# A change to a kernel

A Trainium2 kernel in Tile for eight cores. Each change is traced through the code before it is run; then its result is given, and at the end why.

## The inputs

From the reference program:

~~~python
kernel_name = 'mk_seq_postln_d1_jaxref_r4_5de41b'
~~~

The reference program's inputs, by name, type and shape, before any split over the cores:

~~~text
L0_attn_embedded: bfloat16 [8, 512, 256]
L0_attn_Wq: bfloat16 [256, 256]
L0_attn_bq: bfloat16 [256]
L0_attn_Wk: bfloat16 [256, 256]
L0_attn_bk: bfloat16 [256]
L0_attn_Wv: bfloat16 [256, 256]
L0_attn_bv: bfloat16 [256]
L0_attn_gamma: bfloat16 [256]
L0_attn_beta: bfloat16 [256]
L0_ffn_w1_w: bfloat16 [1024, 256]
L0_ffn_w1_s: bfloat16 [1024]
L0_ffn_w2_w: bfloat16 [1024, 256]
L0_ffn_w2_s: bfloat16 [1024]
L0_ffn_h1_w: bfloat16 [1024, 1024]
L0_ffn_h1_s: bfloat16 [1024]
L0_ffn_h2_w: bfloat16 [1024, 1024]
L0_ffn_h2_s: bfloat16 [1024]
L0_ffn_w3_w: bfloat16 [256, 1024]
L0_ffn_w3_s: bfloat16 [256]
~~~

## The kernel

This version passes the check below.

~~~python
import concourse.bass as bass
from concourse import mybir
from concourse.masks import make_identity
BF = mybir.dt.bfloat16
F32 = mybir.dt.float32
ACT = mybir.ActivationFunctionType
ALU = mybir.AluOpType
AX = mybir.AxisListType
def input_shard_spec():
    return {"L0_attn_embedded": (("core_a", "core_b", "hbm"), None, None)}
def kernel(tc, ins, outs):
    nc = tc.nc
    out = outs[0]
    x_d = ins["L0_attn_embedded"][0]
    SC = 1.0 / float(512.0 ** 0.5)
    EPS = 1e-5
    from contextlib import ExitStack
    with ExitStack() as es:
        cp = es.enter_context(tc.sbuf_pool(name="consts", bufs=1))
        wp = es.enter_context(tc.sbuf_pool(name="weights", bufs=1))
        ap_ = es.enter_context(tc.sbuf_pool(name="acts", bufs=1))
        pp = es.enter_context(tc.sbuf_pool(name="probs", bufs=4))
        tp = es.enter_context(tc.sbuf_pool(name="tmp", bufs=2))
        ps_s = es.enter_context(tc.psum_pool(name="ps_s", bufs=3))
        ps_t = es.enter_context(tc.psum_pool(name="ps_t", bufs=3))
        ps_a = es.enter_context(tc.psum_pool(name="ps_a", bufs=1))
        ps_m = es.enter_context(tc.psum_pool(name="ps_m", bufs=1))
        ET = mybir.EngineType
        es.enter_context(tc.manual_schedule(engines={ET.PE, ET.Activation, ET.DVE, ET.Pool, ET.SP}))
        wz = cp.tile([128, 512], BF, name="wz")
        nc.vector.memset(wz[:], 0.0)
        def warm(n=1):
            wm = ps_m.tile([128, 256], F32, name="mm")
            for _ in range(n):
                nc.tensor.matmul(wm[:], wz[:, 0:128], wz[:, 0:256], start=True, stop=True)
        warm(18)
        wqP = wp.tile([128, 2, 16, 32], BF, name="wqP")
        wkP = wp.tile([128, 2, 16, 32], BF, name="wkP")
        nc.gpsimd.memset(wqP[:], 0.0)
        nc.vector.memset(wkP[:], 0.0)
        def wload(name, d, rows, cols):
            t = wp.tile([128, cols // 128, rows], BF, name=name)
            nc.sync.dma_start_transpose(out=t[:], in_=d)
            return t
        xT = wload("xT", x_d, 512, 256)
        wqT = wload("wqT", ins["L0_attn_Wq"][:, :], 256, 256)
        wkT = wload("wkT", ins["L0_attn_Wk"][:, :], 256, 256)
        wvT = wload("wvT", ins["L0_attn_Wv"][:, :], 256, 256)
        w1T = wload("w1T", ins["L0_ffn_w1_w"][:, :], 1024, 256)
        w2T = wload("w2T", ins["L0_ffn_w2_w"][:, :], 1024, 256)
        h1T = wload("h1T", ins["L0_ffn_h1_w"][:, :], 1024, 1024)
        h2T = wload("h2T", ins["L0_ffn_h2_w"][:, :], 1024, 1024)
        w3T = wload("w3T", ins["L0_ffn_w3_w"][:, :], 256, 1024)
        brow = cp.tile([1, 2, 16, 32], BF, name="brow")
        nc.vector.memset(brow[:], 0.0)
        nc.vector.memset(brow[:, 1, :, 16:17], 1.0)
        nc.scalar.dma_start(out=brow[:, 0, :, 0:16], in_=ins["L0_attn_bq"][:].rearrange("(o h d) -> o h d", o=1, d=16))
        nc.scalar.dma_start(out=brow[:, 1, :, 0:16], in_=ins["L0_attn_bk"][:].rearrange("(o h d) -> o h d", o=1, d=16))
        bvr = cp.tile([1, 256], BF, name="bvr")
        nc.scalar.dma_start(out=bvr[:], in_=ins["L0_attn_bv"][:].rearrange("(o c) -> o c", o=1))
        or1 = cp.tile([1, 128], BF, name="or1")
        nc.vector.memset(or1[:], 1.0)
        x_sb = ap_.tile([128, 4, 256], BF, name="x_sb")
        scr = cp.tile([16, 128], BF, name="scr")
        s1r = cp.tile([128, 1024], BF, name="s1r")
        s2r = cp.tile([128, 1024], BF, name="s2r")
        gam = cp.tile([128, 256], BF, name="gam")
        bet = cp.tile([128, 256], BF, name="bet")
        w3s = cp.tile([128, 256], BF, name="w3s")
        ident = cp.tile([128, 128], BF, name="ident")
        make_identity(nc, ident[:])
        one1 = cp.tile([1, 1], BF, name="one1")
        nc.vector.memset(one1[:], 1.0)
        mps = [cp.tile([128, 4, 32], BF, name="mpad%d" % i) for i in range(4)]
        for m_ in mps:
            nc.vector.memset(m_[:], 0.0)
        vone = cp.tile([128, 32], BF, name="vone")
        nc.vector.memset(vone[:], 0.0)
        nc.vector.memset(vone[:, 16:17], 1.0)
        mhalf = cp.tile([128, 1], F32, name="mhalf")
        nc.vector.memset(mhalf[:], -0.5)
        def padw(P_, T_, eng):
            o, i = P_[:, :, :, 0:16], T_[:].rearrange("p a (h d) -> p a h d", d=16)
            if eng is nc.scalar:
                eng.copy(o, i)
            else:
                eng.tensor_copy(o, i)
        bps = ps_m.tile([128, 8], F32, name="mm")
        for j in range(2):
            for g in range(4):
                nc.tensor.matmul(bps[:, 4 * j + g:4 * j + g + 1],
                                 brow[:, j, 4 * g:4 * g + 4, :].rearrange("p h d -> p (h d)"), one1[:],
                                 start=True, stop=True)
        bcol = cp.tile([128, 8], F32, name="bcol")
        nc.vector.tensor_copy(bcol[:], bps[:])
        scol = cp.tile([128, 16], F32, name="scol")
        def mk_scol():
            sps = ps_m.tile([128, 16], BF, name="mm")
            nc.tensor.transpose(sps[:], scr[:], ident[0:16, 0:16])
            nc.vector.tensor_copy(scol[:], sps[:])
        qT = ap_.tile([128, 4, 512], BF, name="qT")
        kT = ap_.tile([128, 4, 512], BF, name="kT")
        qA = ap_.tile([128, 4, 512], BF, name="qA")
        vF = ap_.tile([128, 4, 16, 32], BF, name="vF")
        vZ = ap_.tile([128, 4, 16, 32], BF, name="vZ")
        nc.gpsimd.memset(vF[:], 0.0)
        nc.gpsimd.memset(vF[:, :, :, 16:17], 1.0)
        nc.gpsimd.memset(vZ[:], 0.0)
        nc.gpsimd.dma_start(out=x_sb[:], in_=x_d.rearrange("(t p) c -> p t c", p=128))
        nc.gpsimd.dma_start(out=s1r[:], in_=ins["L0_ffn_w1_s"][:].partition_broadcast(128))
        nc.gpsimd.dma_start(out=s2r[:], in_=ins["L0_ffn_w2_s"][:].partition_broadcast(128))
        for i, n in enumerate(["h1_s", "h2_s"]):
            nc.gpsimd.dma_start(out=scr[8 * i:8 * i + 8, :], in_=ins["L0_ffn_" + n][:].rearrange("(a b) -> a b", b=128))
        nc.gpsimd.dma_start(out=gam[:], in_=ins["L0_attn_gamma"][:].partition_broadcast(128))
        nc.gpsimd.dma_start(out=bet[:], in_=ins["L0_attn_beta"][:].partition_broadcast(128))
        nc.gpsimd.dma_start(out=w3s[:], in_=ins["L0_ffn_w3_s"][:].partition_broadcast(128))
        def proj_qk(dst, wP, j, g, pool, nm, eng):
            p = pool.tile([128, 512], F32, name=nm)
            for a in range(2):
                nc.tensor.matmul(p[:], wP[:, a, 4 * g:4 * g + 4, :].rearrange("p h d -> p (h d)"), xT[:, a, :],
                                 start=(a == 0), stop=(a == 1))
            bias = bcol[:, 4 * j + g:4 * j + g + 1]
            if eng is nc.scalar:
                nc.scalar.activation(dst[:, g, :], p[:], ACT.Identity, bias=bias)
            else:
                nc.vector.tensor_scalar(out=dst[:, g, :], in0=p[:], scalar1=bias, scalar2=None, op0=ALU.add)
        def proj_half(dst, wP, j, g, f):
            c = slice(256 * f, 256 * f + 256)
            p = ps_t.tile([128, 256], F32, name="st")
            for a in range(2):
                nc.tensor.matmul(p[:], wP[:, a, 4 * g:4 * g + 4, :].rearrange("p h d -> p (h d)"), xT[:, a, c],
                                 start=(a == 0), stop=(a == 1))
            nc.scalar.activation(dst[:, g, c], p[:], ACT.Identity, bias=bcol[:, 4 * j + g:4 * j + g + 1])
        def proj_v(kt):
            p = ps_t.tile([128, 256], F32, name="st")
            for a in range(2):
                nc.tensor.matmul(p[:], xT[:, a, kt * 128:(kt + 1) * 128], wvT[:, a, :], start=(a == 0), stop=False)
            nc.tensor.matmul(p[:], or1[:], bvr[:], start=False, stop=True)
            nc.scalar.copy(vF[:, kt, :, 0:16], p[:].rearrange("p (h d) -> p h d", d=16))
            nc.gpsimd.tensor_copy(vZ[:, kt, :, 0:16], vF[:, kt, :, 0:16])
        def s_head(u, hh):
            g, qt = divmod(u, 4)
            r = slice(32 * hh, 32 * hh + 32)
            s = ps_s.tile([128, 512], F32, name="s")
            nc.tensor.matmul(s[:], qT[r, g, qt * 128:(qt + 1) * 128], kT[r, g, :], start=True, stop=True)
            nc.vector.tensor_reduce(out=mps[u % 4][:, hh, 16:17], in_=s[:], axis=AX.X, op=ALU.max, negate=True)
        def q_part(u):
            g, qt = divmod(u, 4)
            c = slice(qt * 128, qt * 128 + 128)
            p = ps_m.tile([128, 128], F32, name="mm")
            nc.tensor.matmul(p[:], mps[u % 4][:].rearrange("p h d -> p (h d)"), ident[:], start=True, stop=False)
            nc.tensor.matmul(p[:], ident[:], qT[:, g, c], start=False, stop=True)
            nc.scalar.copy(qA[:, g, c], p[:])
        avs = [None] * 4
        Ps = {}
        def t_head(u, hh):
            g, qt = divmod(u, 4)
            c = slice(qt * 128, qt * 128 + 128)
            if hh == 0:
                Ps[u] = pp.tile([128, 4, 4, 128], BF, name="P")
            r = slice(32 * hh, 32 * hh + 32)
            st = ps_t.tile([128, 4, 128], F32, name="st")
            for kt in range(4):
                nc.tensor.matmul(st[:, kt, :], kT[r, g, kt * 128:(kt + 1) * 128], qA[r, g, c], start=True, stop=True)
            nc.scalar.activation(Ps[u][:, hh], st[:], ACT.Exp, scale=SC)
        def quad(si, u, hs):
            tiles = []
            for i in si:
                uu, hh = divmod(i, 4)
                g, qt = divmod(uu, 4)
                r = slice(32 * hh, 32 * hh + 32)
                s_ = ps_s.tile([128, 512], F32, name="s")
                nc.tensor.matmul(s_[:], qT[r, g, qt * 128:(qt + 1) * 128], kT[r, g, :], start=True, stop=True)
                tiles.append((uu, hh, s_))
            if hs:
                g, qt = divmod(u, 4)
                c = slice(qt * 128, qt * 128 + 128)
                if hs[0] == 0:
                    Ps[u] = pp.tile([128, 4, 4, 128], BF, name="P")
                sts = [ps_t.tile([128, 4, 128], F32, name="st") for _ in hs]
                for kt in range(4):
                    for hh, st in zip(hs, sts):
                        r = slice(32 * hh, 32 * hh + 32)
                        nc.tensor.matmul(st[:, kt, :], kT[r, g, kt * 128:(kt + 1) * 128], qA[r, g, c], start=True, stop=True)
                for hh, st in zip(hs, sts):
                    nc.scalar.activation(Ps[u][:, hh], st[:], ACT.Exp, scale=SC)
            for uu, hh, s_ in tiles:
                nc.vector.tensor_reduce(out=mps[uu % 4][:, hh, 16:17], in_=s_[:], axis=AX.X, op=ALU.max, negate=True)
        Pms = {}
        def mask(u):
            g, qt = divmod(u, 4)
            Pms[u] = pp.tile([128, 4, 128], BF, name="Pm")
            nc.gpsimd.affine_select(out=Pms[u][:], in_=Ps[u][:, :, qt, :], pattern=[[0, 4], [-1, 128]],
                                    compare_op=ALU.is_ge, fill=0.0, base=0, channel_multiplier=1)
        def av_part(u):
            g, qt = divmod(u, 4)
            if qt == 0:
                avs[g] = ps_a.tile([128, 512], F32, name="av")
            av = avs[g]
            c = slice(qt * 128, qt * 128 + 128)
            P, Pm = Ps.pop(u), Pms.pop(u)
            mms = [(kt, "F" if kt > qt else "1", False) for kt in range(4)] + [(qt, "Z", True)]
            for n, (kt, w, masked) in enumerate(mms):
                for hh in range(4):
                    r = slice(32 * hh, 32 * hh + 32)
                    W = vone[:] if w == "1" else (vF if w == "F" else vZ)[:, kt, 4 * g + hh, :]
                    nc.tensor.matmul(av[r, c], W, Pm[:, hh, :] if masked else P[:, hh, kt, :],
                                     start=(n == 0), stop=(n == 4), skip_group_check=True)
        x1 = ap_.tile([128, 4, 256], BF, name="x1")
        x1T = ap_.tile([128, 2, 512], BF, name="x1T")
        xb = ap_.tile([128, 4, 256], F32, name="xb")
        def stats(src):
            st6 = tp.tile([128, 6], F32, name="st6")
            mv = tp.tile([128, 2], F32, name="mv")
            rs = tp.tile([128, 1], F32, name="rs")
            nc.vector.bn_stats(st6[:], src)
            nc.vector.bn_aggr(mv[:], st6[:])
            nc.vector.tensor_scalar(out=rs[:], in0=mv[:, 1:2], scalar1=EPS, scalar2=None, op0=ALU.add)
            nc.gpsimd.tensor_tensor(out=rs[:], in0=rs[:], in1=mhalf[:], op=ALU.pow)
            return mv, rs
        def z_steps(g):
            fast = g in (1, 3)
            T = {}
            def tr():
                T["zt"] = tp.tile([128, 16, 32], F32, name="zt")
                nc.vector.transpose(out=T["zt"][:], in_=avs[g][:].rearrange("p (t j) -> p j t", j=16))
            def rec():
                T["rd"] = tp.tile([128, 16, 1], F32, name="rd")
                nc.vector.reciprocal(T["rd"][:], T["zt"][:, :, 16:17])
            eng = nc.vector if fast else nc.gpsimd
            def mul():
                T["y"] = tp.tile([128, 16, 16], F32, name="y")
                eng.tensor_tensor(out=T["y"][:], in0=T["zt"][:, :, 0:16], in1=T["rd"][:].to_broadcast([128, 16, 16]), op=ALU.mult)
                T["yf"] = T["y"][:].rearrange("p j d -> p (j d)")
            def add():
                eng.tensor_tensor(out=T["yf"], in0=T["yf"], in1=x_sb[:, g, :], op=ALU.add)
            def mkstats(key, nm):
                def bn():
                    T["st6"] = tp.tile([128, 6], F32, name="st6")
                    nc.vector.bn_stats(T["st6"][:], T[key])
                def agg():
                    T["mv"] = tp.tile([128, 2], F32, name="mv")
                    nc.vector.bn_aggr(T["mv"][:], T["st6"][:])
                def rs():
                    T["rs"] = tp.tile([128, 1], F32, name="rs")
                    nc.vector.tensor_scalar(out=T["rs"][:], in0=T["mv"][:, 1:2], scalar1=EPS, scalar2=None, op0=ALU.add)
                    nc.gpsimd.tensor_tensor(out=T["rs"][:], in0=T["rs"][:], in1=mhalf[:], op=ALU.pow)
                def nmr():
                    T["nm"] = tp.tile([128, 1], F32, name="nm")
                    nc.vector.scalar_tensor_tensor(out=T["nm"][:], in0=T["mv"][:, 0:1], scalar=-1.0, in1=T["rs"][:],
                                                   op0=ALU.mult, op1=ALU.mult)
                return [bn, agg, rs] + ([nmr] if nm else [])
            def yn():
                T["yn"] = tp.tile([128, 256], F32, name="yn")
                T["ynf"] = T["yn"][:]
            def n1f():
                yn()
                nc.vector.scalar_tensor_tensor(out=T["ynf"], in0=T["yf"], scalar=T["mv"][:, 0:1], in1=gam[:],
                                               op0=ALU.subtract, op1=ALU.mult)
            def n2f():
                nc.vector.scalar_tensor_tensor(out=T["ynf"], in0=T["ynf"], scalar=T["rs"][:], in1=xb[:, g, :],
                                               op0=ALU.mult, op1=ALU.add)
            def n3f():
                nc.vector.tensor_scalar(out=x1[:, g, :], in0=T["ynf"], scalar1=T["mv"][:, 0:1], scalar2=T["rs"][:],
                                        op0=ALU.subtract, op1=ALU.mult)
            def n1s():
                yn()
                nc.scalar.activation(T["ynf"], T["yf"], ACT.Identity, bias=T["nm"][:], scale=T["rs"][:])
            def n2s():
                nc.gpsimd.tensor_tensor(out=T["ynf"], in0=T["ynf"], in1=gam[:], op=ALU.mult)
                nc.gpsimd.tensor_tensor(out=T["ynf"], in0=T["ynf"], in1=xb[:, g, :], op=ALU.add)
            def n3s():
                nc.scalar.activation(x1[:, g, :], T["ynf"], ACT.Identity, bias=T["nm"][:], scale=T["rs"][:])
            def pt():
                T["p"] = ps_m.tile([128, 2, 128], BF, name="mm")
                for a in range(2):
                    nc.tensor.transpose(T["p"][:, a, :], x1[:, g, a * 128:(a + 1) * 128], ident[:])
            def cp_():
                nc.scalar.copy(x1T[:, :, g * 128:(g + 1) * 128], T["p"][:])
            def nop():
                pass
            N = [nop]
            if fast:
                return ([tr, rec, mul, add] + mkstats("yf", False) + N + [n1f, n2f] + mkstats("ynf", False) + N * 2
                        + [n3f] + N * 3 + [pt, cp_])
            return ([tr, rec, mul, add] + N * 3 + mkstats("yf", True)[:3] + N + mkstats("yf", True)[3:] + N + [n1s, n2s] + N * 4
                    + mkstats("ynf", True)[:3] + N + mkstats("ynf", True)[3:] + N + [n3s] + N * 4 + [pt, cp_])
        hA = ap_.tile([128, 8, 512], BF, name="hA")
        hB = ap_.tile([128, 8, 512], BF, name="hB")
        mine = ap_.tile([128, 4, 256], BF, name="mine")
        w1S = wp.tile([128, 2, 1024], BF, name="w1S")
        w2S = wp.tile([128, 2, 1024], BF, name="w2S")
        def l1(tk, ots, pool, nm):
            w = tk.stop - tk.start
            n = len(ots)
            T = {}
            def mm():
                T["ab"] = pool.tile([128, 2, n, w], F32, name=nm)
                for j, W in enumerate((w1S, w2S)):
                    for i, ot in enumerate(ots):
                        for a in range(2):
                            nc.tensor.matmul(T["ab"][:, j, i, :], W[:, a, ot * 128:ot * 128 + 128], x1T[:, a, tk],
                                             start=(a == 0), stop=(a == 1))
            def act():
                T["t"] = tp.tile([128, n, w], F32, name="si", bufs=3)
                nc.scalar.activation(T["t"][:], T["ab"][:, 0], ACT.Tanh, scale=0.5)
                T["b"] = tp.tile([128, n, w], BF, name="sb", bufs=3)
                nc.scalar.activation(T["b"][:], T["ab"][:, 1], ACT.Copy, scale=0.5)
            def dve():
                T["u"] = tp.tile([128, n, w], BF, name="su", bufs=3)
                nc.vector.scalar_tensor_tensor(out=T["u"][:], in0=T["t"][:], scalar=1.0, in1=T["ab"][:, 0],
                                               op0=ALU.add, op1=ALU.mult)
            def pool_():
                nc.gpsimd.tensor_tensor(out=hA[:, ots[0]:ots[0] + n, tk], in0=T["u"][:], in1=T["b"][:], op=ALU.mult)
            return [mm, act, dve, pool_]
        def hid(f, src, W, dst, so, o2):
            tk = slice(f * 256, f * 256 + 256)
            p = ps_t.tile([128, 2, 256], F32, name="st")
            for i in range(2):
                ot = 2 * o2 + i
                for k in range(8):
                    nc.tensor.matmul(p[:, i, :], W[:, k, ot * 128:ot * 128 + 128], src[:, k, tk], start=(k == 0), stop=(k == 7))
            for i in range(2):
                ot = 2 * o2 + i
                nc.scalar.activation(dst[:, ot, tk], p[:, i, :], ACT.Gelu, scale=scol[:, so + ot:so + ot + 1])
        w3S = wp.tile([128, 8, 256], BF, name="w3S")
        def w3_mm(o, g, ks):
            if ks[0] == 0:
                nc.tensor.matmul(o[:], ident[:], x1[:, g, :], start=True, stop=False)
            for k in ks:
                nc.tensor.matmul(o[:], hA[:, k, g * 128:g * 128 + 128], w3S[:, k, :], start=False, stop=(k == 7))
        def w3_fin(os_, gs):
            st6 = [tp.tile([128, 6], F32, name="st6") for _ in gs]
            mv = [tp.tile([128, 2], F32, name="mv") for _ in gs]
            rs = [tp.tile([128, 1], F32, name="rs") for _ in gs]
            R = range(len(gs))
            for i in R:
                nc.vector.bn_stats(st6[i][:], os_[i][:])
            for i in R:
                nc.vector.bn_aggr(mv[i][:], st6[i][:])
            for i in R:
                nc.vector.tensor_scalar(out=rs[i][:], in0=mv[i][:, 1:2], scalar1=EPS, scalar2=None, op0=ALU.add)
            for i in R:
                nc.gpsimd.tensor_tensor(out=rs[i][:], in0=rs[i][:], in1=mhalf[:], op=ALU.pow)
            for i in R:
                nc.vector.tensor_scalar(out=mine[:, gs[i], :], in0=os_[i][:], scalar1=mv[i][:, 0:1], scalar2=rs[i][:],
                                        op0=ALU.subtract, op1=ALU.mult)
        every = ap_.tile([128, 8, 4, 256], BF, name="every")
        def send(g0, n):
            dst = every[:, :, g0:g0 + n, :]
            with tc.collective(replica_groups=[list(range(8))], shared_outs=[dst], sems=1) as cc:
                (recv,) = cc.sems
                cc.remote_dma_broadcast_einops(dst.rearrange("p r t c -> p r (t c)"),
                                               mine[:, g0:g0 + n, :].rearrange("p t c -> p (t c)"),
                                               remote_sem=recv, repeat="R p f -> S p R f")
                cc.wait_inc(recv, 16, acquire=[dst])
            for g in range(g0, g0 + n):
                nc.sync.dma_start(out=out[:, 128 * g:128 * g + 128, :].rearrange("r p c -> p r c"), in_=every[:, :, g, :])
        padw(wqP, wqT, nc.vector)
        padw(wkP, wkT, nc.scalar)
        proj_qk(qT, wqP, 0, 0, ps_s, "s", nc.scalar)
        proj_qk(kT, wkP, 1, 0, ps_t, "st", nc.vector)
        for hh in range(4):
            s_head(0, hh)
        proj_v(0)
        for hh in range(4):
            s_head(1, hh)
            if hh == 1:
                q_part(0)
                proj_v(1)
        s_head(2, 0)
        s_head(2, 1)
        later = [[] for _ in range(64 + 40)]
        for i, kt in ((0, 2), (2, 3)):
            later[i].append(lambda kt=kt: proj_v(kt))
        for i, g, d in ((1, 1, 1), (10, 2, 3), (24, 3, 3)):
            for n in range(4):
                dst, wP, j, f = (kT, wkP, 1, n) if n < 2 else (qT, wqP, 0, n - 2)
                later[i + d * n].append(lambda dst=dst, wP=wP, j=j, g=g, f=f: proj_half(dst, wP, j, g, f))
        later[22].append(mk_scol)
        for q in range(16):
            j, a, hf = q // 8, (q // 4) % 2, q % 4
            later[8 + 2 * q].append(lambda j=j, a=a, c=slice(256 * hf, 256 * hf + 256): nc.gpsimd.tensor_tensor(
                out=(w1S, w2S)[j][:, a, c], in0=(w1T, w2T)[j][:, a, c], in1=(s1r, s2r)[j][:, c], op=ALU.mult))
        for g in range(4):
            later[12 * g].append(lambda g=g: nc.gpsimd.tensor_tensor(
                out=xb[:, g, :], in0=x_sb[:, g, :], in1=bet[:], op=ALU.add))
        def fold3(k):
            nc.gpsimd.tensor_tensor(out=w3S[:, k, :], in0=w3T[:, k, :], in1=w3s[:], op=ALU.mult)
        zend = []
        for g in range(4):
            base = 4 * (4 * g + 5)
            st = z_steps(g)
            if (base + len(st) - 2) % 4 == 3:
                st.insert(-2, lambda: None)
            for i, f in enumerate(st):
                later[base + i].append(f)
            zend.append(base + i)
        for g in range(2):
            for p in range(4):
                for i, f in enumerate(l1(slice(128 * g, 128 * g + 128), [2 * p, 2 * p + 1], ps_s, "s")):
                    later[max(54, zend[g] + 4) + 2 * p + i].append(f)
        assert len(later) > max(zend)
        for u in range(18):
            for d in range(2):
                i0 = 4 * u + 2 * d + 10
                quad([i for i in (i0, i0 + 1) if i < 64], u, [2 * d, 2 * d + 1] if u < 16 else [])
                if d == 0 and u + 1 < 16:
                    q_part(u + 1)
                if d == 1 and u < 16:
                    mask(u)
                if d == 1 and 1 <= u <= 16:
                    av_part(u - 1)
                for f in later[4 * u + 2 * d] + later[4 * u + 2 * d + 1]:
                    f()
        last = zend[1] + 4 + 6 + 3 + 1
        for l in later[72:last]:
            for f in l:
                f()
        fl = [f for l in later[max(last, 72):] for f in l]
        def nxt(n):
            for _ in range(n):
                if fl:
                    fl.pop(0)()
        def l1b(o2):
            A, B = [l1(slice(256, 512), [2 * o2 + i], ps_s, "s") for i in range(2)]
            for a, b in zip(A, B):
                a()
                b()
        for o2 in range(4):
            hid(0, hA, h1T, hB, 0, o2)
            nxt(5 if o2 < 3 else 99)
        for k in range(8):
            fold3(k)
        l1b(0)
        for o2 in range(4):
            hid(0, hB, h2T, hA, 8, o2)
            if o2 < 3:
                l1b(o2 + 1)
        hid(1, hA, h1T, hB, 0, 0)
        oA = [ps_s.tile([128, 256], F32, name="s") for _ in range(2)]
        for t in range(2):
            w3_mm(oA[t], t, range(8))
        w3_fin(oA, [0, 1])
        send(0, 2)
        for o2 in range(1, 4):
            hid(1, hA, h1T, hB, 0, o2)
        for o2 in range(4):
            hid(1, hB, h2T, hA, 8, o2)
        oB = [ps_s.tile([128, 256], F32, name="s") for _ in range(2)]
        for t in range(2):
            w3_mm(oB[t], 2 + t, range(6))
        for t in range(2):
            w3_mm(oB[t], 2 + t, range(6, 8))
        w3_fin(oB, [2, 3])
        send(2, 1)
        send(3, 1)
~~~

## The check

Each version is built for the chip and then run in the instruction-level simulator with its race detector on. The run must end, and the outputs must be finite and agree with the reference within bounds. A version can fail by a data race, a semaphore race, a deadlock, NaN or inf, wrong values, a read of memory that it has not written, or a refusal by the build. The simulator fills memory that was never written with NaN and refuses most reads of bytes that still belong to an earlier tile. Tile gives a tile its slot at its first write; tiles of one tag take their slots in the order in which the code first writes them, while other ready work may be reordered; a deadlock over slots is found when the kernel is built.

## Change 1, to the kernel above

~~~diff
--- before.py
+++ after.py
@@ -323,6 +323,17 @@
             for i in range(2):
                 ot = 2 * o2 + i
                 nc.scalar.activation(dst[:, ot, tk], p[:, i, :], ACT.Gelu, scale=scol[:, so + ot:so + ot + 1])
+        hP = ap_.tile([128, 8, 256], BF, name="hP")
+        def hid_pre(g, q):
+            p = ps_s.tile([128, 2, 128], F32, name="s")
+            for i in range(2):
+                for k in range(8):
+                    nc.tensor.matmul(p[:, i, :], h1T[:, k, (2 * q + i) * 128:(2 * q + i) * 128 + 128],
+                                     hA[:, k, 128 * g:128 * g + 128], start=(k == 0), stop=(k == 7))
+            nc.vector.tensor_copy(hP[:, 2 * q:2 * q + 2, 128 * g:128 * g + 128], p[:])
+        def gelu_pre(q):
+            for ot in (2 * q, 2 * q + 1):
+                nc.scalar.activation(hB[:, ot, 0:256], hP[:, ot, :], ACT.Gelu, scale=scol[:, ot:ot + 1])
         w3S = wp.tile([128, 8, 256], BF, name="w3S")
         def w3_mm(o, g, ks):
             if ks[0] == 0:
@@ -389,9 +400,9 @@
             nc.gpsimd.tensor_tensor(out=w3S[:, k, :], in0=w3T[:, k, :], in1=w3s[:], op=ALU.mult)
         zend = []
         for g in range(4):
-            base = 4 * (4 * g + 5)
+            base = 16 * g + 18
             st = z_steps(g)
-            if (base + len(st) - 2) % 4 == 3:
+            while (base + len(st) - 2) % 4 != 2:
                 st.insert(-2, lambda: None)
             for i, f in enumerate(st):
                 later[base + i].append(f)
@@ -399,7 +410,11 @@
         for g in range(2):
             for p in range(4):
                 for i, f in enumerate(l1(slice(128 * g, 128 * g + 128), [2 * p, 2 * p + 1], ps_s, "s")):
-                    later[max(54, zend[g] + 4) + 2 * p + i].append(f)
+                    later[max(56, zend[0] + 3) // 2 * 2 + 8 * g + 2 * p + i].append(f)
+        h1s = max(56, zend[0] + 3) // 2 * 2 + 9
+        for p in range(4):
+            later[h1s + 2 * p].append(lambda p=p: hid_pre(0, p))
+        last = h1s + 8
         assert len(later) > max(zend)
         for u in range(18):
             for d in range(2):
@@ -413,7 +428,6 @@
                     av_part(u - 1)
                 for f in later[4 * u + 2 * d] + later[4 * u + 2 * d + 1]:
                     f()
-        last = zend[1] + 4 + 6 + 3 + 1
         for l in later[72:last]:
             for f in l:
                 f()
@@ -427,9 +441,10 @@
             for a, b in zip(A, B):
                 a()
                 b()
-        for o2 in range(4):
-            hid(0, hA, h1T, hB, 0, o2)
-            nxt(5 if o2 < 3 else 99)
+        for q in range(4):
+            hid_pre(1, q)
+            gelu_pre(q)
+            nxt(7 if q < 3 else 99)
         for k in range(8):
             fold3(k)
         l1b(0)
~~~

### Trace

1. The diff, hunk by hunk.
 - Adds `hP` (`ap_`, [128, 8, 256] BF, 4096 bytes a partition), `hid_pre(g, q)` (a `ps_s` tile of tag "s", 16 matmuls on `h1T` and `hA`, a VectorE copy into `hP`) and `gelu_pre(q)` (ScalarE, `hP` to `hB[:, ot, 0:256]`).
 - `base` becomes `16 * g + 18`; the padding turns into a `while` that aligns the transpose step to 2 modulo 4.
 - The places of `l1` for g = 0, 1 in `later` move; `h1s`, four `hid_pre(0, p)` entries and `last = h1s + 8` are added.
 - The old `last = zend[1] + 4 + 6 + 3 + 1` goes.
 - The first `hid(0, hA, h1T, hB, 0, o2)` loop becomes `hid_pre(1, q)`, `gelu_pre(q)`, `nxt(7 if q < 3 else 99)`.

2. Space and operands. The tiles come to about 11 KiB of constants, 65 KiB of weights, 68 KiB of acts with `hP`, 20 KiB of probs and 15 KiB of tmp. That is near 180 KiB, well under the roughly 208 KiB usable. The new PSUM tile holds 256 fp32, 1 KiB, inside one bank. `nc.vector.tensor_copy(hP[...], p[:])` reads PSUM on VectorE and writes bf16 to SBUF, which is legal. `gelu_pre` is SBUF to SBUF on ScalarE.

3. Does the second group in `hid_pre`'s bank damage the first? Each i runs k = 0..7 to its end before the next `start=(k == 0)`. The Trainium skill's PSUM page says the first matmul of a group clears the written bits of the bank, not the data. Group 0 is finished by then, so its 128 columns keep their sums.

4. Does the earlier `base` read `avs[g]` too soon? For g = 0, base = 18, run at u = 4, d = 1. There `av_part(u - 1)` = `av_part(3)` is traced before `later[18]`. For g = 3, base = 66, run at u = 16, d = 1, after `av_part(15)`. `avs[g+1]` first appears one u later, after `tr`. The read follows all four quarters.

5. The padding. The slow list has 32 entries; for g = 0 the transpose stands at 18 + 30 = 48, remainder 0, so two are inserted: length 34, `pt` at 50, `cp_` at 51, `zend[0]` = 51. The fast list has 21; for g = 1, 34 + 19 = 53, remainder 1, one inserted: `pt` at 54, `zend[1]` = 55. For g = 2, `zend` = 50 + 33 = 83; for g = 3, 66 + 21 = 87. `len(later)` is 104, so the assert holds. Since `pt` and `cp_` now share one d = 1 half, no `q_part` (d = 0) asks for the single `ps_m` slot between them.

6. The places of `l1`: `max(56, 54) // 2 * 2` = 56. With `return [mm, act, dve, pool_]`, group 0 has `mm` at 56, 58, 60, 62 and `pool_` at 59, 61, 63, 65. Group 1 has `mm` at 64, 66, 68, 70 and `pool_` at 67, 69, 71, 73. `x1T` columns 0:128 are written at 51 and 128:256 at 55, both before their first `mm`.

7. Slots of tag "s", three buffers. The last `quad` score tiles are i = 62, 63 at u = 13, d = 0, before entry 56. An `l1` tile lives from `mm` to `dve`, two entries on. At 65 one `l1` tile is live and `hid_pre(0, 0)` takes another, released by its own copy. At 66 the `dve` of group 1, p = 0 is appended before the `mm` of p = 1. Three slots suffice; no cycle arises.

8. `hid_pre(0, p)` at `h1s` = 56 + 9 = 65, then 67, 69, 71. It reads `hA[:, k, 0:128]` for every k. The last writer is `pool_` of group 0, p = 3, at entry 65. The `l1` entries were appended before the `hid_pre` ones, so within `later[65]` the write is traced first. Tile then makes TensorE await the Pool write. This suspicion closes on the append order.

9. `hid_pre(1, q)` reads `hA[:, k, 128:256]` for k = 0..7. Are all eight chunks written by then? `last` = 65 + 8 = 73. The statement `for l in later[72:last]` runs entry 72 only, since the slice excludes 73. Then `fl = [f for l in later[max(last, 72):] for f in l]` starts with `later[73]`.

10. Contents of `later[73]`: the step of g = 2 at index 23, the step of g = 3 at index 7, and `pool_` of group 1, p = 3. That `pool_` is `nc.gpsimd.tensor_tensor(out=hA[:, ots[0]:ots[0] + n, tk], ...)` with ots = [6, 7] and tk = 128:256. It is not run by the 72 loop; it is the third entry of `fl`.

11. The new loop at q = 0 first calls `hid_pre(1, 0)`, then `gelu_pre(0)`, then `nxt(7)`. Only that `nxt(7)` issues the `pool_`. So the k = 6 and k = 7 matmuls of `hid_pre(1, 0)` read `hA[:, 6:8, 128:256]` before its writer is traced. Is there another writer of those bytes? `hid(0, hB, h2T, hA, 8, o2)` writes `hA` later; `l1b` covers tokens 256:512. No memset touches `hA`. Dependencies follow traced order, so the write is held behind the read instead of the reverse. The bytes are unwritten on every schedule. With X = 56, the writer is at X + 17 and `last` is X + 17, so the miss does not depend on the value of `zend[0]`.

12. The sequel: from q = 1 on the chunks are written. But `hP[:, 0:2, 128:256]` already took the matmul of never-written SBUF, which the simulator holds as NaN, and `gelu_pre(0)` carries it into `hB`. No race is needed, because Tile orders the later Pool write after the TensorE read.

13. The rest: `gelu_pre(q)` reads `hP[:, ot, 0:256]`, halves written by `hid_pre(0, q)` and `hid_pre(1, q)`, both traced earlier. `scol` comes from entry 22. `nxt` at q = 3 drains everything, and `l1b(0)` needs `x1T` columns 256:512 from entries 83 and 87, which that drain issues first.

14. Weighing: slots, space and the moved z steps hold. The one fault is certain: the read of `hA[:, 6:8, 128:256]` by `hid_pre(1, 0)` ahead of its only prior writer. The forecast is a read of never-written memory; its visible form may be the NaN fill, which ranks next.

Verdict before the run: it reads memory that it has not written, or goes out of bounds (chance of passing: 3 in 100).

### Result

The version read memory that it had not written, or went out of bounds.

~~~text
concourse.bass_interp.WorkerFailure: Worker process crashed during simulation: 1 (exit code 1), 2 (exit code 1), 3 (exit code 1), 4 (exit code 1), 5 (exit code 1), 6 (exit code 1), 7 (exit code 1), 8 (exit code 1)
Worker 1 raised RuntimeError: Attempt to read data for sbuf tensor hA_233 (id: 46) accessed memory that's uninitialized
(The other workers' errors are in this exception's `raised`, and on stderr.)
~~~

## Trying a fix

Step 11 found this fault: the message's uninitialized sbuf tensor `hA_233` is `hA`, read at columns 128:256 of chunks 6 and 7. `last = h1s + 8` leaves the writer in `later[73]`. The repair must trace that entry before `hid_pre(1, 0)`; moving `last` by one suffices.

~~~diff
--- before.py
+++ after.py
@@ -415,5 +415,5 @@
         for p in range(4):
             later[h1s + 2 * p].append(lambda p=p: hid_pre(0, p))
-        last = h1s + 8
+        last = h1s + 9
         assert len(later) > max(zend)
         for u in range(18):
~~~

With `last` at 74 the loop over `later[72:last]` runs entries 72 and 73, so all eight chunks of group 1 are written before `hid_pre(1, 0)`. `fl` then starts at entry 74 and holds 24 steps, all drained before `l1b(0)`; none is lost or run twice. The two z steps in entry 73 keep their order. The remaining risk is a second fault, such as a slot cycle, hidden by the first; the slot counts show none. Chance of passing: 93 in 100.

The patched version passed the check.

The run confirms that with `last` at 74 the check passes; the patched version was not run on a chip. The patch cures the fault by tracing the write before its read. It gives up little: the two z steps of entry 73 also leave the interleaved drain, which starts with 24 steps instead of 27. Calling `nxt(3)` ahead of the `hid_pre(1, q)` loop would be another place to mend.

## Why change 1 failed

Tile orders accesses as the code traces them, so a write traced after a read cannot supply it. Before the change, group 1's last `pool_` stood at `zend[1] + 4 + 6 + 3` and `last` was one more, so the write was traced before any `hid(0, ...)`. On a chip the matmul would take whatever SBUF held, and `hP[:, 0:2, 128:256]` would be wrong. This was not run on a chip.

The trace in hindsight. The forecast was right. Steps 9 to 11 decided it, and they hold. The sequel in step 12 did not come about: worker 1 stopped at the refused read, before NaN could pass through `hP` into `hB`. That settles the doubt left in step 14 over the visible form. The pass of the patched version agrees with steps 7 and 14, where no slot cycle was found.

To carry over. When software-pipelined steps sit in numbered lists and a cut index splits them between two drains, compute the index of the last writer. Then check that the exclusive slice end of the first drain lies beyond it, or that the second drain reaches it before the reader is traced.
